# Rescheduled start-up and first-batch slots across all five engines of the cross-attention and ternary FFN kernel

A Trainium2 kernel in raw Bass, reviewed for correctness before it was run.

## The reference

~~~python
import numpy as np
import jax
import jax.numpy as jnp
def _softmax(x, axis=-1):
    return jax.nn.softmax(x, axis=axis)
def _gelu(x):
    return jax.nn.gelu(x, approximate=True)
def _silu(x):
    return jax.nn.silu(x)
def _sigmoid(x):
    return jax.nn.sigmoid(x)
def _layernorm(x, axis=-1, eps=1e-05):
    m = jnp.mean(x, axis=axis, keepdims=True)
    v = jnp.var(x, axis=axis, keepdims=True)
    return (x - m) / jnp.sqrt(v + eps)
def _scatter_add(tgt, idx, src, axis=0):
    return tgt.at[idx].add(src)
def _segment_sum(src, seg, n):
    return jax.ops.segment_sum(src, seg, n)
kernel_name = 'mk_xattn_ffn_d1_seqx_r4_453614'
def setup_inputs(seed: int=0):
    np.random.seed(seed)
    _w = jnp.asarray
    def _rec_inputs():
        import jax
        import jax.numpy as jnp
        _rk = jax.random.key(seed)
        x = -0.000125 + 0.9999 * jax.random.normal(jax.random.fold_in(_rk, 1), (8, 512, 512), jnp.float32)
        _lenS = 512 - jax.random.randint(jax.random.fold_in(_rk, 7), (8,), 0, max(1, 512 // 4) + 1, jnp.int32)
        _lenS2 = 64 - jax.random.randint(jax.random.fold_in(_rk, 8), (8,), 0, max(1, 64 // 4) + 1, jnp.int32)
        _ctx_2048P = jax.random.normal(jax.random.fold_in(_rk, 11), (8, 16, 512), jnp.float32)
        _ctx_2048c = jax.random.dirichlet(jax.random.fold_in(_rk, 511), 0.3 * jnp.ones((16,), jnp.float32), (8, 64))
        _ctx_2048t = jnp.einsum('bsk,bkd->bsd', _ctx_2048c, _ctx_2048P)
        _ctx_2048t = _ctx_2048t * jax.lax.rsqrt(jnp.mean(jnp.square(_ctx_2048t)) + 1e-12) * 0.953939
        ctx_2048 = -0.000514642 + 1.00011 * (_ctx_2048t + 0.3 * jax.random.normal(jax.random.fold_in(_rk, 611), (8, 64, 512), jnp.float32))
        _validS = jnp.arange(512)[None, :] < _lenS[:, None]
        _validS2 = jnp.arange(64)[None, :] < _lenS2[:, None]
        _causal = jnp.tril(jnp.ones((512, 512), dtype=bool))
        mask_BxS2_bk0 = jnp.logical_not(jnp.broadcast_to(_validS2[:, :], (8, 64)))
        return (x, ctx_2048, mask_BxS2_bk0)
    x, ctx_2048, mask_BxS2_bk0 = _rec_inputs()
    def _L0_xattn_setup():
        import jax, jax.numpy as jnp
        import numpy as np
        key = jax.random.key(seed)
        k1, k2, k3 = jax.random.split(key, 3)
        B, S, D, M = (8, 512, 512, 128)
        hidden_states = jax.random.normal(k1, (B, S, D), dtype=jnp.float32)
        memory_tokens = jax.random.normal(k2, (B, M, D), dtype=jnp.float32)
        memory_mask = jax.random.randint(k3, (B, M), 0, 2).astype(jnp.bool_)
        return {'hidden_states': hidden_states, 'memory_tokens': memory_tokens, 'memory_mask': memory_mask}
    _L0_xattn_all = _L0_xattn_setup()
    _L0_xattn_in = {k: v for k, v in _L0_xattn_all.items() if k in ()}
    del _L0_xattn_all
    def _L0_ffn_setup():
        import jax, jax.numpy as jnp
        import numpy as np
        EPS = 1e-08
        def _rmsnorm(x, g):
            return g * (x * jax.lax.rsqrt(jnp.mean(x * x, axis=-1, keepdims=True) + EPS))
        def _act_quant(x):
            scale = 127.0 / jnp.clip(jnp.max(jnp.abs(x), axis=-1, keepdims=True), 0.0001, None)
            y = jnp.clip(jnp.round(x * scale), -128, 127) / scale
            return x + jax.lax.stop_gradient(y - x)
        def _ternary_quant(w):
            s = jnp.mean(jnp.abs(w))
            wq = jnp.round(jnp.tanh(w / (s + EPS))) * jnp.arctanh(s)
            return w + jax.lax.stop_gradient(wq - w)
        def _linear_bit(x, w, g):
            xq = _act_quant(_rmsnorm(x, g))
            wq = _ternary_quant(w)
            return jnp.einsum('bsd,od->bso', xq, wq)
        key = jax.random.key(seed)
        k = jax.random.split(key, 4)
        B, S, D, H = (4, 512, 512, 2048)
        std_up = float(np.sqrt(2.0 / (D + H)))
        std_dn = float(np.sqrt(2.0 / (H + D)))
        return {'x': jax.random.normal(k[0], (B, S, D), dtype=jnp.float32), 'w1': jax.random.normal(k[1], (H, D), dtype=jnp.float32) * std_up, 'g1': jnp.ones((D,), dtype=jnp.float32), 'w2': jax.random.normal(k[2], (H, D), dtype=jnp.float32) * std_up, 'g2': jnp.ones((D,), dtype=jnp.float32), 'w3': jax.random.normal(k[3], (D, H), dtype=jnp.float32) * std_dn, 'g3': jnp.ones((H,), dtype=jnp.float32)}
    _L0_ffn_all = _L0_ffn_setup()
    _L0_ffn_in = {k: v for k, v in _L0_ffn_all.items() if k in ('w1', 'g1', 'w2', 'g2', 'w3', 'g3')}
    del _L0_ffn_all
    return {'x': x, 'ctx_2048': ctx_2048, 'mask_BxS2_bk0': mask_BxS2_bk0, 'L0_ffn_w1': _L0_ffn_in['w1'], 'L0_ffn_g1': _L0_ffn_in['g1'], 'L0_ffn_w2': _L0_ffn_in['w2'], 'L0_ffn_g2': _L0_ffn_in['g2'], 'L0_ffn_w3': _L0_ffn_in['w3'], 'L0_ffn_g3': _L0_ffn_in['g3']}
def reference(x, ctx_2048, mask_BxS2_bk0, L0_ffn_w1, L0_ffn_g1, L0_ffn_w2, L0_ffn_g2, L0_ffn_w3, L0_ffn_g3):
    import jax
    import jax.numpy as jnp
    def _L0_xattn_ref(hidden_states, memory_tokens, memory_mask):
        import jax, jax.numpy as jnp
        import numpy as np
        B, S, D = hidden_states.shape
        scale = 1.0 / jnp.sqrt(jnp.asarray(D, hidden_states.dtype))
        scores = jnp.einsum('bsd,bmd->bsm', hidden_states, memory_tokens) * scale
        neg_inf = jnp.asarray(-1e+30, scores.dtype)
        scores = jnp.where(memory_mask[:, None, :], scores, neg_inf)
        attn = jax.nn.softmax(scores, axis=-1)
        readout = jnp.einsum('bsm,bmd->bsd', attn, memory_tokens)
        valid_b = jnp.any(memory_mask, axis=-1)
        out = jnp.where(valid_b[:, None, None], readout, jnp.zeros_like(readout))
        return out
    def _L0_ffn_ref(x, w1, g1, w2, g2, w3, g3):
        import jax, jax.numpy as jnp
        import numpy as np
        EPS = 1e-08
        def _rmsnorm(x, g):
            return g * (x * jax.lax.rsqrt(jnp.mean(x * x, axis=-1, keepdims=True) + EPS))
        def _act_quant(x):
            scale = 127.0 / jnp.clip(jnp.max(jnp.abs(x), axis=-1, keepdims=True), 0.0001, None)
            y = jnp.clip(jnp.round(x * scale), -128, 127) / scale
            return x + jax.lax.stop_gradient(y - x)
        def _ternary_quant(w):
            s = jnp.mean(jnp.abs(w))
            wq = jnp.round(jnp.tanh(w / (s + EPS))) * jnp.arctanh(s)
            return w + jax.lax.stop_gradient(wq - w)
        def _linear_bit(x, w, g):
            xq = _act_quant(_rmsnorm(x, g))
            wq = _ternary_quant(w)
            return jnp.einsum('bsd,od->bso', xq, wq)
        swish = jax.nn.silu(_linear_bit(x, w1, g1))
        x_v = _linear_bit(x, w2, g2)
        h = swish * x_v
        return _linear_bit(h, w3, g3)
    x = x + _L0_xattn_ref(_layernorm(x, axis=-1), ctx_2048, mask_BxS2_bk0)
    x = x + _L0_ffn_ref(_layernorm(x, axis=-1), L0_ffn_w1, L0_ffn_g1, L0_ffn_w2, L0_ffn_g2, L0_ffn_w3, L0_ffn_g3)
    return x
_drawn_inputs = setup_inputs
def setup_inputs(seed=0):
    import zlib
    import numpy as np
    out = dict(_drawn_inputs(seed))
    spreads = {'L0_ffn_g1': (1.0, 0.2), 'L0_ffn_g2': (1.0, 0.2), 'L0_ffn_g3': (1.0, 0.2)}
    factors = {}
    for name, (base, spread) in spreads.items():
        noise = np.random.default_rng([zlib.crc32(name.encode()), seed]).standard_normal(out[name].shape)
        drawn = base * np.exp(spread * noise) if base else spread * noise
        out[name] = jnp.asarray(drawn.astype(out[name].dtype))
    for name, factor in factors.items():
        out[name] = (out[name] * factor).astype(out[name].dtype)
    return out
~~~

## The kernel before

This version passed the check below.

Parts that the change does not touch are left out, as marked.

~~~python
from contextlib import ExitStack
import concourse.bass as bass
from concourse import mybir
ALU = mybir.AluOpType
ACT = mybir.ActivationFunctionType
AX_X = mybir.AxisListType.X
F32 = mybir.dt.float32
BF16 = mybir.dt.bfloat16
I16 = mybir.dt.int16
U8 = mybir.dt.uint8
P = 128
NEG = 1e30
LN_EPS = 1e-5
RMS_EPS = 1e-8
ACT_MAX_FLOOR = 1e-4
QMAX = 127.0
MAGIC = 1.5 * 2.0 ** 23
CODE = 0x4000
def bit_ffn_xattn(nc, x, xT, ctx_rows, mask, maskT, w1T, w2T, w3T, g1, g2, g3, out):
    B, S, D = x.shape
    M = ctx_rows.shape[1]
    H = g3.shape[0]
    KD = D // P
    KH = H // P
    TPB = S // P
    NT = B * TPB
    NCH = 4
    CH = H // NCH
    HB = 8
    HALF = HB * P
    NHALF = H // HALF
    WC = 4
    WN = D * H // P // WC
    SPLIT = B // 2
    assert CH == 512 and KD * 2 == HB and TPB == 4 and 2 * M == P and D == 512
    with ExitStack() as ctx:
        def sb(name, shape, dt=F32):
            return ctx.enter_context(nc.sbuf_tensor(name, shape, dt))
        def ps(name, shape, dt=F32):
            return ctx.enter_context(nc.psum_tensor(name, shape, dt))
        def sem(name):
            return ctx.enter_context(nc.semaphore(name))
        X = sb("X", [P, NT * D])
        stageA = X[:, SPLIT * TPB * D:]
        stageB = sb("stageB", [P, KD * H])
        W1q = sb("W1q", [P, NCH, KD, CH], BF16)
        W2q = sb("W2q", [P, NCH, KD, CH], BF16)
        W3q = sb("W3q", [P, KH, D], BF16)
        xTs = sb("xTs", [P, KD, TPB, P])
        g12b = sb("g12b", [P, 2, D])
        g3b = sb("g3b", [P, H])
        ctxc = sb("ctxc", [M, D])
# ... lines 53 to 80 left out
        identb = sb("identb", [P, P], BF16)
        wabs = sb("wabs", [P, 3, WC])
        wsum = sb("wsum", [P, 3])
        ws = sb("ws", [P, 3])
# ... lines 85 to 104 left out
        NZ = 4
# ... lines 106 to 109 left out
        sg = [sb(f"sg{i}", [P, CH]) for i in range(2)]
        hp, gh, v3 = (stageB[:, i * H:(i + 1) * H] for i in range(3))
        q3T = stageB[:, 3 * H:3 * H + H // 2].bitcast(BF16).rearrange("p (k q) -> p k q", q=P)
        hss = sb("hss", [P, NHALF])
        hm = sb("hm", [P, NCH])
# ... lines 115 to 125 left out
        T = ps("T", [P, HB, P], BF16)
        DN = ps("DN", [P, D])
        R = [ps(f"R{i}", [P, D]) for i in range(2)]
# ... lines 129 to 138 left out
        s_gain3_in = sem("gain3_in")
        s_gains_in = sem("gains_in")
        s_ctxc_in = sem("ctxc_in")
        s_ctxr_in = sem("ctxr_in")
        s_xT_in = sem("xT_in")
        s_x_in = sem("x_in")
        s_w1_abs = sem("w1_abs")
        s_w2_abs = sem("w2_abs")
        s_w3_abs = sem("w3_abs")
        s_w_tot = sem("w_tot")
        s_w_totred = sem("w_totred")
# ... lines 150 to 152 left out
        s_w1_tanh = sem("w1_tanh")
        s_w2_tanh = sem("w2_tanh")
        s_w3_tanh = sem("w3_tanh")
        s_w1_q = sem("w1_q")
        s_w2_q = sem("w2_q")
        s_w3_q = sem("w3_q")
        s_coef_step = sem("coef_step")
        s_coef_arg = sem("coef_arg")
# ... lines 161 to 218 left out
        s_stored = sem("stored")
        w_in = [[sem(f"w{i + 1}_in_{k}") for k in range(WC)] for i in range(3)]
        def xtile(t):
            return X[:, bass.ds(t * D, D)]
# ... lines 223 to 225 left out
        W2f = W2q[:, :, :, :].rearrange("p c k n -> p (c k n)")
        W3f = W3q[:, :, :].rearrange("p k n -> p (k n)")
        block = ctx.enter_context(nc.Block())
        def batches(eng, slot):
            def four(b, **kw):
                for j in range(TPB):
                    slot(b, j, **kw)
            four(0, first=True, attn=True, prep=True)
            with eng.Fori(1, B - 2) as b:
                four(b, attn=True, prep=True)
            four(B - 2, attn=True)
            four(B - 1, last=True)
        def later(t, n=1):
            return not (isinstance(t, int) and t < n)
        @block.sync
        def _(sp):
            def load_ctxc(a):
                if later(a):
                    sp.wait_ge(s_cc_made, a)
                sp.dma_start(ctxc[:, :], ctx_rows[a]).then_inc(s_ctxc_in, 16)
            def load_ctxr(a):
                if later(a):
                    sp.wait_ge(s_ro_ps, 2 * a)
                for h in range(2):
                    sp.dma_start(ctxr[h * M:(h + 1) * M, :], ctx_rows[a]).then_inc(s_ctxr_in, 16)
            def load_xT(a):
                if later(a):
                    sp.wait_ge(s_scores_ps, a)
                sp.dma_start(xTs[:, :, :, :].rearrange("p k j q -> p (k j q)"), xT[a]).then_inc(s_xT_in, 16)
            def load_x(a):
                if later(a):
                    sp.wait_ge(s_x_in, a * 16)
                dst = X[:, bass.ds(a * (TPB * D), TPB * D)]
                sp.dma_start(dst, x[a].rearrange("(p j) d -> p (j d)", p=P)).then_inc(s_x_in, 16)
            def load_w(dst, w, k, landed):
                sp.dma_start(dst[:, k * WN:(k + 1) * WN], w[:, k * WN:(k + 1) * WN]).then_inc(landed, 16)
            def store(b, j, t):
                sp.wait_ge(s_x2_made, t + 1)
                dst = out[b].rearrange("(p j) d -> p j d", p=P)[:, j, :]
                sp.dma_start(dst, xtile(t)).then_inc(s_stored, 16)
            load_ctxc(0)
            load_xT(0)
            sp.dma_start(mask8[:, :], mask.partition_broadcast(P)).then_inc(s_mask_in, 16)
            sp.dma_start(mask8T[:, :], maskT).then_inc(s_mask_in, 16)
            load_x(0)
            for k in range(WC):
                load_w(stageA, w1T, k, w_in[0][k])
            load_ctxr(0)
            for k in range(WC):
                load_w(stageB[:, :], w2T, k, w_in[1][k])
            for i, g in enumerate((g1, g2)):
                sp.dma_start(g12b[:, i, :], g.partition_broadcast(P)).then_inc(s_gains_in, 16)
            load_ctxc(1)
            load_xT(1)
            load_x(1)
            sp.dma_start(g3b[:, :], g3.partition_broadcast(P)).then_inc(s_gain3_in, 16)
            load_ctxr(1)
            for k in range(WC):
                sp.wait_ge(s_w1_q, k + 1)
                load_w(stageA, w3T, k, w_in[2][k])
                if k < SPLIT - 2:
                    load_x(k + 2)
            sp.wait_ge(s_w3_q, WC)
            for a in range(SPLIT, B):
                load_x(a)
            def slot(b, j, first=False, last=False, attn=False, prep=False):
                if not (first and j < 2):
                    if j < 2:
                        store(b - 1, j + TPB - 2, b * TPB + j - 2)
                    else:
                        store(b, j - 2, b * TPB + j - 2)
                if prep and j == 0:
                    load_ctxc(b + 2)
                if prep and j == 1:
                    load_xT(b + 2)
                if prep and j == 3:
                    load_ctxr(b + 2)
            batches(sp, slot)
            for j in range(TPB - 2, TPB):
                store(B - 1, j, NT - TPB + j)
            sp.wait_ge(s_stored, 16 * NT)
        @block.gpsimd
        def _(pool):
            nc.gpsimd.memset(identf[:, :], 0.0).then_inc(s_ident_zero, 1)
            nc.gpsimd.memset(identb[:, :], 0.0).then_inc(s_ident_zero, 1)
            nc.gpsimd.memset(mhalf[:, :], -0.5).then_inc(s_const_mhalf, 1)
            pool.wait_ge(s_ident_zero, 2)
            for t, done in ((identf, s_ident_f), (identb, s_ident_b)):
                nc.gpsimd.affine_select(out=t[:, :], in_=t[:, :], compare_op=ALU.not_equal, fill=1.0, base=0,
                                        pattern=[[-1, P]], channel_multiplier=1).then_inc(done, 1)
            pool.wait_ge(s_const_mhalf, 1)
            def attention(a):
                pool.wait_ge(s_x_mv, a + 1)
                pool.nop(nofuse=True)
# ... lines 320 to 326 left out
                nc.gpsimd.tensor_scalar(rs[:, :], xrs[:, :], float(D) ** -0.5, 0.0, ALU.mult, ALU.add).then_inc(s_rs_made, 1)
            def stage_a_mean(t, j):
                pool.wait_ge(s_x1_made, t + 1)
                if later(t):
                    pool.wait_ge(s_a_ga, 2 * t)
                pool.nop(nofuse=True)
                nc.gpsimd.tensor_scalar(anm[:, :], x1sum[:, j:j + 1], -1.0 / D, 0.0, ALU.mult, ALU.add).then_inc(s_a_nm, 1)
            def stage_a_root(t):
                pool.wait_ge(s_a_vs, t + 1)
                pool.nop(nofuse=True)
# ... lines 337 to 376 left out
                    if later(t):
                        pool.wait_ge(s_t3_ps, NHALF * (t - 1) + h + 1)
                    pool.nop(nofuse=True)
                    nc.gpsimd.tensor_scalar(v3[:, h * HALF:(h + 1) * HALF], gh[:, h * HALF:(h + 1) * HALF],
                                            hf[:, :], MAGIC + CODE, ALU.mult, ALU.add).then_inc(s_v3_made, 1)
            steps = [0]
            def step(ins):
                steps[0] += 1
                ins.then_inc(s_coef_step, 1)
                pool.wait_ge(s_coef_step, steps[0])
            def arctanh_series(i):
                cols = slice(i, i + 1)
                sv, r, sq = ws[:, cols], ser[:, cols], sqr[:, cols]
                pool.wait_ge(s_w_mean, i + 1)
                nc.gpsimd.tensor_scalar(arg[:, 0, cols], sv, 1.0, 1.0, ALU.mult, ALU.add).then_inc(s_coef_arg, 1)
                nc.gpsimd.tensor_scalar(arg[:, 1, cols], sv, -1.0, 1.0, ALU.mult, ALU.add).then_inc(s_coef_arg, 1)
                step(nc.gpsimd.tensor_tensor(sq, sv, sv, ALU.mult))
                step(nc.gpsimd.tensor_scalar(r, sq, 1.0 / 17, 1.0 / 15, ALU.mult, ALU.add))
                for k in range(13, 0, -2):
                    step(nc.gpsimd.tensor_scalar(r, r, sq, 1.0 / k, ALU.mult, ALU.add))
                step(nc.gpsimd.tensor_scalar(low[:, cols], sv, 0.25, 1.0, ALU.is_lt, ALU.mult))
                step(nc.gpsimd.tensor_scalar(r, r, sv, low[:, cols], ALU.mult, ALU.mult))
                step(nc.gpsimd.tensor_scalar(high[:, cols], low[:, cols], -0.5, 0.5, ALU.mult, ALU.add))
            def arctanh_choice(c0, c1, n):
                cols = slice(c0, c1)
                r = ser[:, cols]
                pool.wait_ge(s_coef_ln, n)
                step(nc.gpsimd.tensor_tensor(lns[:, 0, cols], lns[:, 0, cols], lns[:, 1, cols], ALU.subtract))
                step(nc.gpsimd.tensor_tensor(high[:, cols], high[:, cols], lns[:, 0, cols], ALU.mult))
                step(nc.gpsimd.tensor_tensor(r, r, high[:, cols], ALU.add))
                nc.gpsimd.tensor_scalar(wc[:, cols], r, 1.0 / QMAX, 0.0, ALU.mult, ALU.add).then_inc(s_coef_ready, 1)
                pool.wait_ge(s_coef_ready, n)
            attention(0)
            arctanh_series(0)
            stage_a_mean(0, 0)
            stage_a_root(0)
            round_12(0)
            stage_a_mean(1, 1)
            stage_a_root(1)
            arctanh_series(1)
            arctanh_choice(0, 2, 1)
            stage_a_worth(0, 0)
            pool.wait_ge(s_gain3_in, 16)
            def slot(b, j, first=False, last=False, attn=False, prep=False):
                t = b * TPB + j
                ahead = not (last and j >= TPB - 2)
                if first and j == 0:
                    pool.wait_ge(s_w2_q, WC)
                gain_3(t, 0)
                gain_3(t, 1)
                if not (last and j == TPB - 1):
                    round_12(t + 1)
                    stage_a_worth(t + 1, (j + 1) % NZ)
                if ahead:
                    stage_a_mean(t + 2, (j + 2) % TPB)
                if attn and j == 0:
                    attention(b + 1)
                gain_3(t, 2)
                gain_3(t, 3)
                stage_h_root(t, j % NZ)
                if ahead:
                    stage_a_root(t + 2)
                round_3(t)
                if first and j == 1:
                    arctanh_series(2)
                    arctanh_choice(2, 3, 2)
            batches(pool, slot)
        @block.scalar
        def _(act):
            def attention_ccT(a):
                act.wait_ge(s_ccT_ps, a + 1)
                if later(a):
                    act.wait_ge(s_scores_ps, a)
                nc.scalar.copy(ccT[:, :, :].rearrange("p k m -> p (k m)"), R[0][:, 0:KD * M]).then_inc(s_ccT_made, 1)
            def attention_exp(a):
                act.wait_ge(s_rs_made, a + 1)
                act.wait_ge(s_sd_made, a + 1)
                if later(a):
                    act.wait_ge(s_probT_ps, a)
                for j in range(TPB):
                    nc.scalar.activation(prob[:, j, :], sd[:, j, :], ACT.Exp, scale=rs[:, j:j + 1],
                                         accum_out=psum_p[:, j:j + 1]).then_inc(s_prob_made, 1)
            def attention_probT(a):
                act.wait_ge(s_probT_ps, a + 1)
                nc.scalar.copy(probT[:, :, :].rearrange("p i q -> p (i q)"), R[0][:, 0:TPB // 2 * P])\
                    .then_inc(s_probT_made, 1)
            def stage_a_var(t):
                act.wait_ge(s_a_nm, t + 1)
                if later(t):
                    act.wait_ge(s_a_vk, t)
                nc.scalar.activation(junk_a[:, :], xtile(t), ACT.Square, bias=anm[:, :], accum_out=avs[:, :])\
                    .then_inc(s_a_vs, 1)
            def evac_12(t, q):
                act.wait_ge(s_t12_ps, t + 1)
                nc.scalar.activation(q12T[q][:, :, :].rearrange("p k q -> p (k q)"), Tint.rearrange("p k q -> p (k q)"),
                                     ACT.Copy, bias=-float(CODE)).then_inc(s_q12_made, 1)
            def evac_3(t, h):
                act.wait_ge(s_t3_ps, NHALF * t + h + 1)
                if later(t):
                    act.wait_ge(s_down_ps, t)
                nc.scalar.activation(q3T[:, h * HB:(h + 1) * HB, :].rearrange("p k q -> p (k q)"),
# ... lines 478 to 481 left out
                    act.wait_ge(s_a_sc, t + 1)
                if later(t) or n >= 2:
                    act.wait_ge(s_hp_made, NCH * t + n - 1)
                nc.scalar.activation(sg[n % 2][:, :], S1[n % 2][:, :], ACT.Silu, scale=asc[z][:, 0:1])\
                    .then_inc(s_silu_made, 1)
            def square(t, h):
                act.wait_ge(s_hp_made, NCH * t + (h + 1) * NCH // NHALF)
                if later(t):
                    act.wait_ge(s_h_sum, t)
                nc.scalar.activation(junk[:, h * HALF:(h + 1) * HALF], hp[:, h * HALF:(h + 1) * HALF], ACT.Square,
                                     accum_out=hss[:, h:h + 1]).then_inc(s_sq_made, 1)
            def weight_abs(i, src, k, done):
                act.wait_ge(w_in[i][k], 16)
                unused = (W1f, W2f, W3f)[i]
                nc.scalar.activation(unused[:, k * WN:(k + 1) * WN], src[:, k * WN:(k + 1) * WN], ACT.Abs,
                                     accum_out=wabs[:, i, k:k + 1]).then_inc(done, 1)
            def weight_tanh(i, src, k, done):
                act.wait_ge(s_w_inv, i + 1)
                chunk = src[:, k * WN:(k + 1) * WN]
                nc.scalar.activation(chunk, chunk, ACT.Tanh, scale=winv[:, i:i + 1]).then_inc(done, 1)
            def logs(c0, c1, n):
                act.wait_ge(s_coef_arg, 2 * c1)
                nc.scalar.activation(lns[:, :, c0:c1], arg[:, :, c0:c1], ACT.Ln).then_inc(s_coef_ln, 1)
            attention_ccT(0)
            weight_abs(0, stageA, 0, s_w1_abs)
            weight_abs(0, stageA, 1, s_w1_abs)
            attention_exp(0)
            weight_abs(0, stageA, 2, s_w1_abs)
            attention_probT(0)
            weight_tanh(0, stageA, 0, s_w1_tanh)
            weight_tanh(0, stageA, 1, s_w1_tanh)
            stage_a_var(0)
            weight_tanh(0, stageA, 2, s_w1_tanh)
            weight_tanh(0, stageA, 3, s_w1_tanh)
            for k in range(2, WC):
                weight_abs(1, stageB[:, :], k, s_w2_abs)
            stage_a_var(1)
            weight_tanh(1, stageB[:, :], 0, s_w2_tanh)
            evac_12(0, 0)
            weight_tanh(1, stageB[:, :], 1, s_w2_tanh)
            logs(0, 2, 1)
            def slot(b, j, first=False, last=False, attn=False, prep=False):
                t = b * TPB + j
                old = not (first and j == 0)
                for n in range(NCH):
                    silu(t, n, j % NZ)
                    if n < 2 and first and j == 0:
                        weight_tanh(1, stageB[:, :], n + 2, s_w2_tanh)
                    if n == 0 and attn and j == 0:
                        attention_ccT(b + 1)
                    if n == 1 and attn and j == 1:
                        attention_probT(b + 1)
                    if n >= 1 and first and j == 1:
                        weight_tanh(2, stageA, n - 1, s_w3_tanh)
                    if n in (1, 2) and old:
                        if n == 2:
                            square(t, 0)
                        evac_3(t - 1, n - 1)
                if not old:
                    square(t, 0)
                if not (last and j == TPB - 1):
                    evac_12(t + 1, (j + 1) % 2)
                square(t, 1)
                if first and j == 1:
                    weight_tanh(2, stageA, WC - 1, s_w3_tanh)
                if not (last and j >= TPB - 2):
                    stage_a_var(t + 2)
                if attn and j == 0:
                    attention_exp(b + 1)
                if first and j == 0:
                    for k in range(2, WC):
                        weight_abs(2, stageA, k, s_w3_abs)
                if first and j == 1:
                    logs(2, 3, 2)
            batches(act, slot)
            for h in range(NHALF):
                evac_3(NT - 1, h)
        @block.vector
        def _(dve):
            def attention_cc(a):
                dve.wait_ge(s_ctxc_in, 16 * (a + 1))
                nc.vector.bn_stats(cstat[:, :], ctxc[:, :]).then_inc(s_cc_stat, 1)
                dve.wait_ge(s_cc_stat, a + 1)
                dve.nop(nofuse=True)
                nc.vector.bn_aggr(cmean[:, :], cstat[:, :]).then_inc(s_cc_mean, 1)
                dve.wait_ge(s_cc_mean, a + 1)
                if later(a):
                    dve.wait_ge(s_ccT_ps, a)
                nc.vector.tensor_scalar(cc[:, :], ctxc[:, :], cmean[:, 0:1], mcol[:, bass.ds(a, 1)],
                                        ALU.subtract, ALU.mult).then_inc(s_cc_made, 1)
            def attention_xstat(a, tiles):
                if tiles[0] == 0:
                    dve.wait_ge(s_x_in, 16 * (a + 1))
                for j in tiles:
                    nc.vector.bn_stats(xstat[:, j, :], xtile(a * TPB + j)).then_inc(s_x_stat, 1)
                if tiles[-1] == TPB - 1:
                    dve.wait_ge(s_x_stat, TPB * (a + 1))
                    if later(a):
                        dve.wait_ge(s_x_ve, a)
                    dve.nop(nofuse=True)
                    for j in range(TPB):
                        ins = nc.vector.bn_aggr(xmv[:, j, :], xstat[:, j, :])
                    ins.then_inc(s_x_mv, 1)
            def attention_softmax(a):
                dve.wait_ge(s_scores_ps, a + 1)
                bias = mbias[:, bass.ds(a, 1), :].broadcast_to([P, TPB, M])
                nc.vector.tensor_tensor(sm[:, :, :], R[1][:, 0:TPB * M].rearrange("p (j m) -> p j m", j=TPB), bias,
                                        ALU.add).then_inc(s_scores_made, 1)
# ... lines 590 to 597 left out
            def attention_norm(a):
# ... lines 599 to 601 left out
                nc.vector.tensor_scalar(rval[:, :], rinv[:, :], valid[:, bass.ds(a, 1)], None, ALU.mult)\
                    .then_inc(s_rval_made, 1)
            def attention_x1(a, i):
                if i == 0:
                    dve.wait_ge(s_rval_made, a + 1)
# ... lines 607 to 612 left out
            def stage_a_gain(t):
# ... lines 614 to 616 left out
                for i in range(2):
                    nc.vector.scalar_tensor_tensor(out=ga[:, i, :], in0=xtile(t), scalar=anm[:, :], in1=g12b[:, i, :],
                                                   op0=ALU.add, op1=ALU.mult).then_inc(s_a_ga, 1)
            def stage_a_max(t):
                dve.wait_ge(s_a_ga, 2 * (t + 1))
                nc.vector.tensor_reduce(am[:, :], ga[:, :, :], AX_X, ALU.max, apply_absolute_value=True)\
                    .then_inc(s_a_am, 1)
            def stage_a_factor(t, q):
                dve.wait_ge(s_a_am, t + 1)
                dve.wait_ge(s_a_k, t + 1)
# ... lines 627 to 658 left out
            def result(t):
# ... lines 660 to 662 left out
                nc.vector.scalar_tensor_tensor(out=xt, in0=DN[:, :], scalar=hsc[:, :], in1=xt, op0=ALU.mult,
                                               op1=ALU.add).then_inc(s_x2_made, 1)
            def weight_abs(i, src, k, done):
                dve.wait_ge(w_in[i][k], 16)
                nc.vector.tensor_reduce(wabs[:, i, k:k + 1], src[:, k * WN:(k + 1) * WN], AX_X, ALU.add,
                                        apply_absolute_value=True).then_inc(done, 1)
            def weight_mean(i):
                n = i + 1
                dve.wait_ge(s_w_tot, n)
                nc.vector.tensor_reduce(wsum[:, i:n], DN[:, 0:WC], AX_X, ALU.add).then_inc(s_w_totred, 1)
                dve.wait_ge(s_w_totred, n)
                nc.vector.tensor_scalar(ws[:, i:n], wsum[:, i:n], 1.0 / (D * H), None, ALU.mult).then_inc(s_w_mean, 1)
                nc.vector.tensor_scalar(wse[:, i:n], wsum[:, i:n], 1.0 / (D * H), RMS_EPS, ALU.mult, ALU.add).then_inc(s_w_eps, 1)
                dve.wait_ge(s_w_eps, n)
                nc.vector.reciprocal(winv[:, i:n], wse[:, i:n]).then_inc(s_w_inv, 1)
            def weight_round(src, dst, k, done_tanh, done):
                dve.wait_ge(done_tanh, k + 1)
                nc.vector.tensor_scalar(dst[:, k * WN:(k + 1) * WN], src[:, k * WN:(k + 1) * WN], MAGIC, MAGIC,
                                        ALU.add, ALU.subtract).then_inc(done, 1)
            nc.vector.memset(ones[:, :], 1.0).then_inc(s_const_ones, 1)
            dve.wait_ge(s_mask_in, 32)
            nc.vector.tensor_copy(mcol[:, :], mask8T[:, :]).then_inc(s_mask_ready, 1)
            nc.vector.tensor_scalar(mbias[:, :, :].rearrange("p b m -> p (b m)"), mask8[:, :], NEG, -NEG,
                                    ALU.mult, ALU.add).then_inc(s_mask_ready, 1)
            nc.vector.tensor_copy(maskf[:, :, :].rearrange("p b m -> p (b m)"), mask8[:, :]).then_inc(s_mask_f, 1)
            dve.wait_ge(s_mask_ready, 2)
            attention_cc(0)
            dve.wait_ge(s_mask_f, 1)
            nc.vector.tensor_reduce(valid[:, :], maskf[:, :, :], AX_X, ALU.max).then_inc(s_valid_ready, 1)
            dve.wait_ge(s_valid_ready, 1)
            attention_xstat(0, range(TPB))
            attention_softmax(0)
            attention_norm(0)
            weight_abs(0, stageA, 3, s_w1_abs)
            weight_mean(0)
            weight_abs(1, stageB[:, :], 0, s_w2_abs)
            attention_x1(0, 0)
            weight_round(stageA, W1f, 0, s_w1_tanh, s_w1_q)
            weight_abs(1, stageB[:, :], 1, s_w2_abs)
            dve.wait_ge(s_gains_in, 32)
            stage_a_gain(0)
            stage_a_max(0)
            stage_a_factor(0, 0)
            weight_round(stageA, W1f, 1, s_w1_tanh, s_w1_q)
            weight_mean(1)
            attention_x1(0, 1)
            weight_round(stageB[:, :], W2f, 0, s_w2_tanh, s_w2_q)
            weight_round(stageA, W1f, 2, s_w1_tanh, s_w1_q)
            weight_round(stageA, W1f, 3, s_w1_tanh, s_w1_q)
            stage_a_gain(1)
            stage_a_max(1)
            stage_a_factor(1, 1)
            attention_cc(1)
            weight_round(stageB[:, :], W2f, 1, s_w2_tanh, s_w2_q)
            attention_xstat(1, range(TPB))
            def slot(b, j, first=False, last=False, attn=False, prep=False):
                t = b * TPB + j
                ahead = not (last and j >= TPB - 2)
                if not (first and j < 2):
                    result(t - 2)
                gate(t, 0)
                if first and j == 1:
                    weight_mean(2)
                if first and j == 0:
                    weight_round(stageB[:, :], W2f, 2, s_w2_tanh, s_w2_q)
                gate(t, 1)
                if first and j == 0:
                    weight_round(stageB[:, :], W2f, 3, s_w2_tanh, s_w2_q)
                if attn and j == 1:
                    attention_norm(b + 1)
                max_3(t, 0)
                if prep and j == 2:
                    attention_xstat(b + 2, (1,))
                if prep and j == 3:
                    attention_cc(b + 2)
                gate(t, 2)
                if first and j == 1:
                    weight_round(stageA, W3f, 0, s_w3_tanh, s_w3_q)
                max_3(t, 1)
                if attn and j == 0:
                    attention_softmax(b + 1)
                if prep and j == 0:
                    attention_xstat(b + 2, (0,))
                gate(t, 3)
                if first and j == 1:
                    weight_round(stageA, W3f, 1, s_w3_tanh, s_w3_q)
                max_3(t, 2)
                if ahead:
                    stage_a_gain(t + 2)
                max_3(t, 3)
                if ahead:
                    stage_a_max(t + 2)
                stage_h_factor(t, j % NZ, j % 2)
                if ahead:
                    stage_a_factor(t + 2, j % 2)
                if first and j == 0:
                    for k in range(2):
                        weight_abs(2, stageA, k, s_w3_abs)
                if first and j == 1:
                    for k in range(2, WC):
                        weight_round(stageA, W3f, k, s_w3_tanh, s_w3_q)
                    dve.wait_ge(s_coef_ready, 2)
                if not (first and j == 0):
                    worth_3(t - 1, (j + 1) % 2)
                if attn and j in (1, 2):
                    attention_x1(b + 1, j - 1)
                if prep and j == 3:
                    attention_xstat(b + 2, (2, 3))
            batches(dve, slot)
            result(NT - 2)
            dve.wait_ge(s_x2_made, NT - 1)
            worth_3(NT - 1, (NT - 1) % 2)
            result(NT - 1)
        @block.tensor
        def _(pe):
            pe.wait_ge(s_ident_f, 1)
            pe.wait_ge(s_ident_b, 1)
            pe.wait_ge(s_const_ones, 1)
            def attention_ccT(a):
                pe.wait_ge(s_cc_made, a + 1)
                if later(a):
                    pe.wait_ge(s_x1_made, TPB * a)
                pe.nop(nofuse=True)
                for k in range(KD):
                    mm = nc.tensor.transpose(R[0][:, k * M:(k + 1) * M], cc[:, k * P:(k + 1) * P], identf[0:M, 0:M])
                mm.then_inc(s_ccT_ps, 1)
            def attention_scores(a):
                pe.wait_ge(s_ccT_made, a + 1)
                pe.wait_ge(s_xT_in, 16 * (a + 1))
                for j in range(TPB):
                    for k in range(KD):
                        mm = nc.tensor.matmul(R[1][:, j * M:(j + 1) * M], xTs[:, k, j, :], ccT[:, k, :],
                                              start=(k == 0), stop=(k == KD - 1))
                mm.then_inc(s_scores_ps, 1)
            def attention_probT(a):
                pe.wait_ge(s_prob_made, TPB * (a + 1))
                for i in range(TPB // 2):
# ... lines 800 to 802 left out
            def attention_readout(a, i):
# ... lines 804 to 811 left out
                mm.then_inc(s_ro_ps, 1)
            def weight_total(i, done):
                pe.wait_ge(done, WC)
                if i > 0:
                    pe.wait_ge(s_w_totred, i)
                nc.tensor.matmul(DN[:, 0:WC], ones[:, :], wabs[:, i, :], start=True, stop=True).then_inc(s_w_tot, 1)
            def transpose_12(t):
                pe.wait_ge(s_v12_made, 2 * (t + 1))
# ... lines 820 to 828 left out
            def transpose_3(t, h, last=False):
                pe.wait_ge(s_v3_made, NHALF * t + h + 1)
                if h == 0:
                    pe.wait_ge(s_q12_made, t + 1 if last else t + 2)
                else:
                    pe.wait_ge(s_q3_made, NHALF * t + h)
                codes = lowhalf(v3[:, h * HALF:(h + 1) * HALF])
                for k in range(HB):
                    mm = nc.tensor.transpose(T[:, k, :], codes[:, k * P:(k + 1) * P], identb[:, :])
                mm.then_inc(s_t3_ps, 1)
            def up(t, n, q):
                if n == 0:
                    pe.wait_ge(s_q12_made, t + 1)
                for i, (bank, w, wq, done, used) in enumerate(((S1, W1q, s_w1_q, s_up1_ps, s_silu_made),
                                                               (S2, W2q, s_w2_q, s_up2_ps, s_hp_made))):
                    if later(t) or n >= 2:
                        pe.wait_ge(used, NCH * t + n - 1)
                    if not later(t):
                        pe.wait_ge(wq, n + 1)
                    for k in range(KD):
                        mm = nc.tensor.matmul(bank[n % 2][:, :], q12T[q][:, i * KD + k, :], w[:, n, k, :],
                                              start=(k == 0), stop=(k == KD - 1))
                    mm.then_inc(done, 1)
            def down(t):
                pe.wait_ge(s_q3_made, NHALF * (t + 1))
                if later(t):
                    pe.wait_ge(s_x2_made, t)
                for k in range(KH):
                    if not later(t) and k % (KH // WC) == 0:
                        pe.wait_ge(s_w3_q, k // (KH // WC) + 1)
                    mm = nc.tensor.matmul(DN[:, :], q3T[:, k, :], W3q[:, k, :], start=(k == 0), stop=(k == KH - 1))
                mm.then_inc(s_down_ps, 1)
            attention_ccT(0)
            attention_scores(0)
            attention_probT(0)
            weight_total(0, s_w1_abs)
            for i in range(2):
                attention_readout(0, i)
            transpose_12(0)
            weight_total(1, s_w2_abs)
            def slot(b, j, first=False, last=False, attn=False, prep=False):
                t = b * TPB + j
                old = not (first and j == 0)
                q = j % 2
                a = b + 1
                up(t, 0, q)
                if attn and j == 0:
                    attention_ccT(a)
                if first and j == 1:
                    weight_total(2, s_w3_abs)
                up(t, 1, q)
                if attn and j == 0:
                    attention_scores(a)
                if attn and j == 1:
                    attention_probT(a)
                if attn and j == 2:
                    attention_readout(a, 1)
                if old:
                    transpose_3(t - 1, 0)
                up(t, 2, q)
                if attn and j == 1:
                    attention_readout(a, 0)
                if old:
                    transpose_3(t - 1, 1)
                up(t, 3, q)
                if not (last and j == TPB - 1):
                    transpose_12(t + 1)
                if first and j == 1:
                    pe.wait_ge(s_w_totred, 3)
                if old:
                    down(t - 1)
            batches(pe, slot)
            for h in range(NHALF):
                transpose_3(NT - 1, h, last=True)
            down(NT - 1)
def kernel(**inputs):
    import numpy as np
    import concourse.bacc as bacc
    from concourse.bass_utils import run_bass_kernel_spmd
    P_ = 128
    x = np.asarray(inputs["x"])
    Bn, Sn, Dn = x.shape
    Tn = Sn // P_
    mask = np.asarray(inputs["mask_BxS2_bk0"])
    def blocks(w, chunks):
        K, N = w.shape
        w = w.reshape(K // P_, P_, chunks, N // chunks).transpose(1, 2, 0, 3)
        return np.ascontiguousarray(w).reshape(P_, K // P_ * N)
    arrays = {
# ... lines 918 to 924 left out
        "w3T": blocks(np.asarray(inputs["L0_ffn_w3"]).T, 1),
        "g1": np.ascontiguousarray(inputs["L0_ffn_g1"]),
        "g2": np.ascontiguousarray(inputs["L0_ffn_g2"]),
        "g3": np.ascontiguousarray(inputs["L0_ffn_g3"]),
    }
    nc = bacc.Bacc("TRN2", target_bir_lowering=False, num_devices=1)
    args = [nc.dram_tensor(f"in_{n}", a.shape, mybir.dt.from_np(a.dtype), kind="ExternalInput").ap()
            for n, a in arrays.items()]
    out = nc.dram_tensor("out_x2", (Bn, Sn, Dn), F32, kind="ExternalOutput").ap()
# ... lines 934 to 937 left out
~~~

## The change

The change shortens the start-up of the fused kernel, where weight quantization, the first attention block and the first FFN tiles compete for the same engines. The g1/g2 gains are loaded ahead of w2, and the w2 total and the logarithms move earlier. Work that tile 0 does not need at once (the second half of the batch 0 residual, the batch 1 statistics, the scaling of tile 1) moves into the first slot. The absolute sums of w3 are split three to ScalarE and one to VectorE, and its rounding is spread over the second slot. The arithmetic is meant to stay the same.

~~~diff
--- before.py
+++ after.py
@@ -270,12 +270,12 @@
             load_x(0)
             for k in range(WC):
                 load_w(stageA, w1T, k, w_in[0][k])
             load_ctxr(0)
+            for i, g in enumerate((g1, g2)):
+                sp.dma_start(g12b[:, i, :], g.partition_broadcast(P)).then_inc(s_gains_in, 16)
             for k in range(WC):
                 load_w(stageB[:, :], w2T, k, w_in[1][k])
-            for i, g in enumerate((g1, g2)):
-                sp.dma_start(g12b[:, i, :], g.partition_broadcast(P)).then_inc(s_gains_in, 16)
             load_ctxc(1)
             load_xT(1)
             load_x(1)
             sp.dma_start(g3b[:, :], g3.partition_broadcast(P)).then_inc(s_gain3_in, 16)
@@ -409,14 +409,14 @@
             attention(0)
             arctanh_series(0)
             stage_a_mean(0, 0)
             stage_a_root(0)
+            stage_a_mean(1, 1)
             round_12(0)
-            stage_a_mean(1, 1)
-            stage_a_root(1)
             arctanh_series(1)
             arctanh_choice(0, 2, 1)
             stage_a_worth(0, 0)
+            stage_a_root(1)
             pool.wait_ge(s_gain3_in, 16)
             def slot(b, j, first=False, last=False, attn=False, prep=False):
                 t = b * TPB + j
                 ahead = not (last and j >= TPB - 2)
@@ -428,18 +428,19 @@
                     round_12(t + 1)
                     stage_a_worth(t + 1, (j + 1) % NZ)
                 if ahead:
                     stage_a_mean(t + 2, (j + 2) % TPB)
-                if attn and j == 0:
-                    attention(b + 1)
+                if first and j == 1:
+                    arctanh_series(2)
                 gain_3(t, 2)
                 gain_3(t, 3)
                 stage_h_root(t, j % NZ)
                 if ahead:
                     stage_a_root(t + 2)
+                if attn and j == 0:
+                    attention(b + 1)
                 round_3(t)
                 if first and j == 1:
-                    arctanh_series(2)
                     arctanh_choice(2, 3, 2)
             batches(pool, slot)
         @block.scalar
         def _(act):
@@ -514,20 +515,23 @@
             weight_tanh(0, stageA, 2, s_w1_tanh)
             weight_tanh(0, stageA, 3, s_w1_tanh)
             for k in range(2, WC):
                 weight_abs(1, stageB[:, :], k, s_w2_abs)
+            weight_tanh(1, stageB[:, :], 0, s_w2_tanh)
+            logs(0, 2, 1)
+            evac_12(0, 0)
             stage_a_var(1)
-            weight_tanh(1, stageB[:, :], 0, s_w2_tanh)
-            evac_12(0, 0)
             weight_tanh(1, stageB[:, :], 1, s_w2_tanh)
-            logs(0, 2, 1)
             def slot(b, j, first=False, last=False, attn=False, prep=False):
                 t = b * TPB + j
                 old = not (first and j == 0)
                 for n in range(NCH):
                     silu(t, n, j % NZ)
                     if n < 2 and first and j == 0:
                         weight_tanh(1, stageB[:, :], n + 2, s_w2_tanh)
+                    if n == 1 and first and j == 0:
+                        for k in range(2):
+                            weight_abs(2, stageA, k, s_w3_abs)
                     if n == 0 and attn and j == 0:
                         attention_ccT(b + 1)
                     if n == 1 and attn and j == 1:
                         attention_probT(b + 1)
@@ -548,10 +552,9 @@
                     stage_a_var(t + 2)
                 if attn and j == 0:
                     attention_exp(b + 1)
                 if first and j == 0:
-                    for k in range(2, WC):
-                        weight_abs(2, stageA, k, s_w3_abs)
+                    weight_abs(2, stageA, 2, s_w3_abs)
                 if first and j == 1:
                     logs(2, 3, 2)
             batches(act, slot)
             for h in range(NHALF):
@@ -704,18 +707,14 @@
             stage_a_max(0)
             stage_a_factor(0, 0)
             weight_round(stageA, W1f, 1, s_w1_tanh, s_w1_q)
             weight_mean(1)
-            attention_x1(0, 1)
+            attention_cc(1)
             weight_round(stageB[:, :], W2f, 0, s_w2_tanh, s_w2_q)
             weight_round(stageA, W1f, 2, s_w1_tanh, s_w1_q)
             weight_round(stageA, W1f, 3, s_w1_tanh, s_w1_q)
             stage_a_gain(1)
-            stage_a_max(1)
-            stage_a_factor(1, 1)
-            attention_cc(1)
             weight_round(stageB[:, :], W2f, 1, s_w2_tanh, s_w2_q)
-            attention_xstat(1, range(TPB))
             def slot(b, j, first=False, last=False, attn=False, prep=False):
                 t = b * TPB + j
                 ahead = not (last and j >= TPB - 2)
                 if not (first and j < 2):
@@ -724,11 +723,14 @@
                 if first and j == 1:
                     weight_mean(2)
                 if first and j == 0:
                     weight_round(stageB[:, :], W2f, 2, s_w2_tanh, s_w2_q)
+                    stage_a_max(1)
+                    stage_a_factor(1, 1)
                 gate(t, 1)
                 if first and j == 0:
                     weight_round(stageB[:, :], W2f, 3, s_w2_tanh, s_w2_q)
+                    attention_x1(0, 1)
                 if attn and j == 1:
                     attention_norm(b + 1)
                 max_3(t, 0)
                 if prep and j == 2:
@@ -741,27 +743,30 @@
                 max_3(t, 1)
                 if attn and j == 0:
                     attention_softmax(b + 1)
                 if prep and j == 0:
+                    if first:
+                        attention_xstat(1, range(TPB))
                     attention_xstat(b + 2, (0,))
                 gate(t, 3)
                 if first and j == 1:
                     weight_round(stageA, W3f, 1, s_w3_tanh, s_w3_q)
                 max_3(t, 2)
                 if ahead:
                     stage_a_gain(t + 2)
+                if first and j == 1:
+                    weight_round(stageA, W3f, 2, s_w3_tanh, s_w3_q)
                 max_3(t, 3)
                 if ahead:
                     stage_a_max(t + 2)
+                if first and j == 1:
+                    weight_round(stageA, W3f, 3, s_w3_tanh, s_w3_q)
                 stage_h_factor(t, j % NZ, j % 2)
                 if ahead:
                     stage_a_factor(t + 2, j % 2)
                 if first and j == 0:
-                    for k in range(2):
-                        weight_abs(2, stageA, k, s_w3_abs)
-                if first and j == 1:
-                    for k in range(2, WC):
-                        weight_round(stageA, W3f, k, s_w3_tanh, s_w3_q)
+                    weight_abs(2, stageA, 3, s_w3_abs)
+                if first and j == 1:
                     dve.wait_ge(s_coef_ready, 2)
                 if not (first and j == 0):
                     worth_3(t - 1, (j + 1) % 2)
                 if attn and j in (1, 2):
@@ -863,21 +868,21 @@
             attention_probT(0)
             weight_total(0, s_w1_abs)
             for i in range(2):
                 attention_readout(0, i)
+            weight_total(1, s_w2_abs)
             transpose_12(0)
-            weight_total(1, s_w2_abs)
             def slot(b, j, first=False, last=False, attn=False, prep=False):
                 t = b * TPB + j
                 old = not (first and j == 0)
                 q = j % 2
                 a = b + 1
                 up(t, 0, q)
                 if attn and j == 0:
                     attention_ccT(a)
+                up(t, 1, q)
                 if first and j == 1:
                     weight_total(2, s_w3_abs)
-                up(t, 1, q)
                 if attn and j == 0:
                     attention_scores(a)
                 if attn and j == 1:
                     attention_probT(a)
~~~

## The check

The check is the build for the chip, then a run in the instruction-level simulator with its race detector on. The run must end, and the outputs must be finite and agree with the reference within bounds. The ways it can end:

A. it passes
B. a data race: two accesses to the same memory (SBUF, PSUM or DRAM) that nothing orders, a PSUM bank conflict among them
C. a semaphore race: a wait that different increments can meet, or an increment or clear that is not ordered with a wait and can change what the wait sees
D. deadlock or hang: instructions wait on each other for ever, whether the build finds the cycle, the simulator stops, or the run times out
E. NaN or inf turns up in an output or on the way
F. wrong values: finite, but they differ from the reference by more than the check allows
G. a read of memory that was never written or still holds another tile's data, or an access out of bounds
H. the build refuses the kernel: no space, an operand or instruction that the hardware rules do not allow, or a check of the builder such as low-precision accumulation
I. the chip stops the program with an error

## The review, before the run

**Moved residual, `attention_x1(0, 1)` (highest risk).** It used to run in the VectorE prologue. It now runs in slot (0,0), after `gate(t, 1)` and `weight_round(stageB[:, :], W2f, 3, ...)`. What waits for it is `s_x1_made`.

- The pool's `stage_a_mean` waits for `s_x1_made` at `t + 1`, so the count is one per tile and four per batch. `attention_x1(0, 0)` supplies 2 and `attention_x1(0, 1)` supplies the other 2.
- Pool `stage_a_mean(0)` and `stage_a_mean(1)` need 1 and 2, which `attention_x1(0, 0)` covers.
- TensorE slot (0,0) runs `up(0, 0)`, then `attention_ccT(1)`, then `up(0, 1)`. `attention_ccT(1)` has `later(1)` true, so `pe.wait_ge(s_x1_made, TPB * a)` asks for 4.
- VectorE reaches `attention_x1(0, 1)` only after `gate(0, 1)`. The body of `gate` is not shown, but it combines `sg[1]` with `S2[1]`, so it must wait for `silu(0, 1)` and the second `s_up2_ps`. Both come from `up(0, 1)`.

This closes a ring. TensorE holds `up(0, 1)` behind `s_x1_made >= 4`. VectorE holds the third and fourth increments behind `gate(0, 1)`, which needs `up(0, 1)`. Engine streams run in program order, so neither side can step around the other.

ScalarE does not break the ring. After `silu(0, 0)` and `weight_tanh(1, ..., 2)` it enters `attention_ccT(1)` and waits for `s_ccT_ps >= 2`, which TensorE has not issued. The pool waits for `s_w2_q >= 4`, and the fourth rounding also sits after `gate(0, 1)`. SP waits for `s_w3_q` before its later loads.

In every later batch, both halves of `attention_x1(b, ·)` run in slots j = 1 and 2 of batch b-1, before `attention_ccT(b + 1)`. Only the first slot has the cycle. The old prologue position satisfied the count before the slot began.

**Other moves, checked as far as the stall and beyond.**

- `anm`: `stage_a_mean(1)` overwrites it after `s_a_ga >= 2`. The ScalarE reader `stage_a_var(0)` is covered because `stage_a_root(0)`, earlier on the pool, waits for `s_a_vs >= 1`. Safe.
- `ga`: `stage_a_max(1)` moves into the slot but still waits for `s_a_ga >= 4`. `stage_a_gain(2)` follows it, behind the wait for `s_a_am >= 2` in `stage_a_factor(1, 1)`, which `stage_a_max(1)` increments. Safe.
- `stage_a_factor(1, 1)` needs `s_a_k >= 2` from `stage_a_root(1)`. That needs `stage_a_var(1)`, which ScalarE runs after `evac_12(0, 0)` and before slot 0. No cycle.
- `logs(0, 2, 1)` needs `s_coef_arg >= 4`, from `arctanh_series(1)` after `round_12(0)`. Neither depends on ScalarE work behind the logs. Safe.
- `weight_total(1)` before `transpose_12(0)`: `DN` is guarded by `s_w_totred >= 1`, and `T` is not involved. Safe.
- `attention_cc(1)` needs `s_ctxc_in >= 32` and `s_ccT_ps >= 1`. The load needs only `s_cc_made >= 1`. Safe.
- `s_gains_in`: two DMAs give 32 and the wait is 32. `g12b` has no earlier user. Safe.
- `s_w3_abs`: ScalarE does chunks 0, 1, 2 and VectorE does 3, so four increments against `WC`. Each waits for its own `w_in[2][k]`, and SP loads chunk k only after `s_w1_q >= k + 1`. Safe.
- `W3f` as scratch for Abs: rounding starts only after `s_w3_tanh`, which follows the total of all four sums. Safe.
- `weight_round` for w3 keeps order 0 to 3, so the `s_w3_q` counts still match the waits in `down(0)`.
- Shapes, dtypes, buffers and formulas are unchanged, so nothing suggests a build refusal, NaN or wrong values.

**Least trusted place:** `attention_x1(0, 1)` placed after `gate(t, 1)`, against `pe.wait_ge(s_x1_made, TPB * a)` in `attention_ccT(1)`. The only escape would be a `gate(0, 1)` that does not wait for `up(0, 1)`, and that would read an unwritten bank.

A 3%, B 2%, C 1%, D 92%, E 0.5%, F 0.5%, G 0.5%, H 0.3%, I 0.2%

Forecast: D

## The result

The version deadlocked.

~~~text
DeadlockException: Deadlock detected!
simulate(): machine quiescent with 5 timeline(s) still parked — deadlock:
  core 0 I-1262: parked on SemWait { wait: SyncWait { sync_type: semaphore, id: 136, ant_name: Some("ccT_ps"), wait_mode: sem_ge_imm, wait_value: Some(2), wait_reg: None }, receive_overhead_ns: 4 }
  core 0 I-2016: parked on SemWait { wait: SyncWait { sync_type: semaphore, id: 170, ant_name: Some("silu_made"), wait_mode: sem_ge_imm, wait_value: Some(2), wait_reg: None }, receive_overhead_ns: 11 }
  core 0 I-3261: parked on SemWait { wait: SyncWait { sync_type: semaphore, id: 153, ant_name: Some("x1_made"), wait_mode: sem_ge_imm, wait_value: Some(4), wait_reg: None }, receive_overhead_ns: 12 }
  core 0 I-333: parked on SemWait { wait: SyncWait { sync_type: semaphore, id: 127, ant_name: Some("w2_q"), wait_mode: sem_ge_imm, wait_value: Some(4), wait_reg: None }, receive_overhead_ns: 8 }
  core 0 I-92: parked on SemWait { wait: SyncWait { sync_type: semaphore, id: 128, ant_name: Some("w3_q"), wait_mode: sem_ge_imm, wait_value: Some(4), wait_reg: None }, receive_overhead_ns: 0 }
  Core 0: DVE waits for ACT, ACT waits for PE, PE waits for DVE.
  The program has branches, so an instruction said to be still to come may never run.
  Core 0: DVE is stuck at I-2016 (EventSemaphore, just before kernel.py:642): silu_made (Sem170) is 1 and must be >= 2. ACT I-1265 (Activation, kernel.py:486) would add 1, but comes 2 instructions after I-1262, where ACT is stuck; 62 more instructions would add to it.
  Core 0: ACT is stuck at I-1262 (EventSemaphore, just before kernel.py:451): ccT_ps (Sem136) is 1 and must be >= 2. PE I-3265 (Matmult, kernel.py:792) would add 1, but comes 4 instructions after I-3261, where PE is stuck; 2 more instructions would add to it.
  Core 0: PE is stuck at I-3261 (EventSemaphore, just before kernel.py:792): x1_made (Sem153) is 2 and must be >= 4. DVE I-2021 (TensorScalarPtr, kernel.py:614) would add 1, but comes 3 instructions after I-2016, where DVE is stuck; 13 more instructions would add to it.
  Core 0: PL is stuck at I-333 (EventSemaphore, just before kernel.py:365): w2_q (Sem127) is 3 and must be >= 4. DVE I-2019 (TensorScalarPtr, kernel.py:683) would add 1, but comes 2 instructions after I-2016, where DVE is stuck.
  Core 0: SP is stuck at I-92 (EventSemaphore, just before kernel.py:259): w3_q (Sem128) is 0 and must be >= 4. DVE I-2111 (TensorScalarPtr, kernel.py:683) would add 1, but comes 55 instructions after I-2016, where DVE is stuck; 3 more instructions would add to it.
~~~

## The repair

A later version passed the same check. Against the failing version:

~~~diff
--- before.py
+++ after.py
@@ -569,18 +569,20 @@
                 nc.vector.bn_aggr(cmean[:, :], cstat[:, :]).then_inc(s_cc_mean, 1)
                 dve.wait_ge(s_cc_mean, a + 1)
                 if later(a):
                     dve.wait_ge(s_ccT_ps, a)
                 nc.vector.tensor_scalar(cc[:, :], ctxc[:, :], cmean[:, 0:1], mcol[:, bass.ds(a, 1)],
                                         ALU.subtract, ALU.mult).then_inc(s_cc_made, 1)
             def attention_xstat(a, tiles):
                 if tiles[0] == 0:
                     dve.wait_ge(s_x_in, 16 * (a + 1))
+                    if later(a):
+                        dve.wait_ge(s_x_mv, a)
                 for j in tiles:
                     nc.vector.bn_stats(xstat[:, j, :], xtile(a * TPB + j)).then_inc(s_x_stat, 1)
                 if tiles[-1] == TPB - 1:
                     dve.wait_ge(s_x_stat, TPB * (a + 1))
                     if later(a):
                         dve.wait_ge(s_x_ve, a)
                     dve.nop(nofuse=True)
                     for j in range(TPB):
                         ins = nc.vector.bn_aggr(xmv[:, j, :], xstat[:, j, :])
@@ -702,18 +704,19 @@
             attention_x1(0, 0)
             weight_round(stageA, W1f, 0, s_w1_tanh, s_w1_q)
             weight_abs(1, stageB[:, :], 1, s_w2_abs)
             dve.wait_ge(s_gains_in, 32)
             stage_a_gain(0)
             stage_a_max(0)
             stage_a_factor(0, 0)
             weight_round(stageA, W1f, 1, s_w1_tanh, s_w1_q)
             weight_mean(1)
+            attention_x1(0, 1)
             attention_cc(1)
             weight_round(stageB[:, :], W2f, 0, s_w2_tanh, s_w2_q)
             weight_round(stageA, W1f, 2, s_w1_tanh, s_w1_q)
             weight_round(stageA, W1f, 3, s_w1_tanh, s_w1_q)
             stage_a_gain(1)
             weight_round(stageB[:, :], W2f, 1, s_w2_tanh, s_w2_q)
             def slot(b, j, first=False, last=False, attn=False, prep=False):
                 t = b * TPB + j
                 ahead = not (last and j >= TPB - 2)
@@ -723,19 +726,18 @@
                 if first and j == 1:
                     weight_mean(2)
                 if first and j == 0:
                     weight_round(stageB[:, :], W2f, 2, s_w2_tanh, s_w2_q)
                     stage_a_max(1)
                     stage_a_factor(1, 1)
                 gate(t, 1)
                 if first and j == 0:
                     weight_round(stageB[:, :], W2f, 3, s_w2_tanh, s_w2_q)
-                    attention_x1(0, 1)
                 if attn and j == 1:
                     attention_norm(b + 1)
                 max_3(t, 0)
                 if prep and j == 2:
                     attention_xstat(b + 2, (1,))
                 if prep and j == 3:
                     attention_cc(b + 2)
                 gate(t, 2)
                 if first and j == 1:
~~~

## Which parts matter

Each of these was run through the same check:

- only the part of the repair at lines 578 to 578 (from `for j in tiles:`) of the failing version: deadlocked, as before
- only the part of the repair at lines 711 to 711 (from `attention_cc(1)`) of the failing version: failed with a data race ("PsumBankConflict: PSUM bank conflict (core 0): DVE READ(R1) and the earlier PE WRITE(R1) both use PSUM bank 7, partitions 0-31, and nothing orders them: the earlier instruction is PE instruction #72 and engine DVE is only synchronized with PE instructions through #56. Two engines may not access one 2048-byte PSUM bank within the same 32-partition quadrant at the same time, reads included and whether or not their bytes overlap (here partitions 0-127 on PE and 0-127 on DVE): the bank is one single-ported RAM per partition and the hardware does not arbitrat")
- only the part of the repair at lines 732 to 732 (from `attention_x1(0, 1)`) of the failing version: deadlocked, as before
- the repair without its part at lines 578 to 578 (from `for j in tiles:`) of the failing version: failed with a data race ("RaceCondition: Single-core race (core 0) / WRITE(xstat) without proper synchronization with prior op READ(xstat) which is DVE instruction #72, but this WRITE is only synchronized with DVE instructions through #71. / Prior Instruction I-2045 : DVE BNStatsAggregate out=[dt.float32@xmv_set:[[8, 128], [1, 2]]] in=[dt.float32@xstat_set:[[24, 128], [1, 6]]] ")
- the repair without its part at lines 711 to 711 (from `attention_cc(1)`) of the failing version: deadlocked, as before
- the repair without its part at lines 732 to 732 (from `attention_x1(0, 1)`) of the failing version: failed with a data race ("PsumBankConflict: PSUM bank conflict (core 0): DVE READ(R1) and the earlier PE WRITE(R1) both use PSUM bank 7, partitions 0-31, and nothing orders them: the earlier instruction is PE instruction #72 and engine DVE is only synchronized with PE instructions through #56. Two engines may not access one 2048-byte PSUM bank within the same 32-partition quadrant at the same time, reads included and whether or not their bytes overlap (here partitions 0-127 on PE and 0-127 on DVE): the bank is one single-ported RAM per partition and the hardware does not arbitrat")

## Why

**The fault.** The change moves `attention_x1(0, 1)` from the VectorE prologue into slot (0,0), below `gate(t, 1)`. That call supplies the third and fourth increments of `s_x1_made`. Code order per engine in slot (0,0):

- VectorE: `gate(0, 1)`, then `weight_round(..., 3, ...)`, then `attention_x1(0, 1)`.
- ScalarE: `silu(0, 0)`, `weight_tanh(1, ..., 2)`, `attention_ccT(1)`, then `silu(0, 1)`.
- TensorE: `up(0, 0)`, `attention_ccT(1)`, then `up(0, 1)`.

TensorE stops in `attention_ccT(1)` at `pe.wait_ge(s_x1_made, TPB * a)`: the value is 2 and 4 is needed. Both missing increments lie behind VectorE's `gate(0, 1)`, which waits for `silu_made` >= 2. `silu(0, 1)`, which would give the second, lies behind ScalarE's `attention_ccT(1)`, which waits for `ccT_ps` >= 2. Those transposes lie behind TensorE's own wait. This is the tool's "DVE waits for ACT, ACT waits for PE, PE waits for DVE."

The other two engines are victims. The pool waits for the fourth `s_w2_q`, which follows `gate(0, 1)`. SP waits for `s_w3_q` >= 4, whose roundings come in slot (0,1).

**A second fault, hidden behind the first.** In slot (0,0), `attention_xstat(1, range(TPB))` now stands directly before `attention_xstat(b + 2, (0,))`. The second call writes `xstat[:, 0, :]` after waiting only for `s_x_in`, a load. Nothing makes it wait for the `bn_aggr` reads of batch 1. VectorE never reached this point in the failing run.

**The repair.**

- Line 711 puts `attention_x1(0, 1)` back after `weight_mean(1)` in the prologue, so `s_x1_made` reaches 4 without any slot work. Alone it takes the run past the deadlock, but that run then fails with the bank conflict described next; without it the deadlock stays.
- Line 732 deletes the copy in the slot. Alone it still deadlocks, since nothing then gives increments 3 and 4 before slot work that TensorE itself holds up. Without it the call runs twice. TensorE, released by the first call, writes R1 with nothing to order that write against the second call's read, and the check reports the bank 7 conflict. The writer is most likely `attention_scores(1)`, the next code there that writes `R[1]`.
- Line 578 adds `dve.wait_ge(s_x_mv, a)`. `s_x_mv` is incremented by the last `bn_aggr` of each batch, so the wait orders the new writes after the old reads. Alone it leaves the deadlock; without it the run fails with the `xstat` race. It has no part in the deadlock.

All three parts are needed: the first two together move the call back, and the third adds an ordering wait. Removing TensorE's wait instead would be wrong (not run): it protects R until batch 0's residual has read it.

**Not settled.** The body of `gate` and most of that of `attention_x1` are left out. Whether moving ScalarE's `attention_ccT(1)` below `silu(0, 1)` would change anything is not run; TensorE would still hold `up(0, 1)` behind the same wait. The other moves in the change remain in the passing version.

## On a chip

The deadlock would hang a chip as well: by the code, each of the three engines waits in its own stream for an increment that another holds back. The Trainium skill's page "Debugging Trainium Hangs" names unsatisfiable semaphore waits as a cause of kernel hangs. Whether the hidden `xstat` overwrite would give wrong data on a chip is not shown.

## The review in hindsight

The forecast was right. The step that decided it was putting a number on `pe.wait_ge(s_x1_made, TPB * a)`, 4 for batch 1, and then asking where increments 3 and 4 stand in VectorE's order relative to `gate(t, 1)`. It also predicted the pool's wait on `s_w2_q`.

The review drew the ring between TensorE and VectorE and rightly said that ScalarE "does not break the ring", naming its wait for `s_ccT_ps >= 2`. The reported ring runs through that wait: `silu(0, 1)` is held behind ScalarE's `attention_ccT(1)`.

One flaw is real, in "Other moves, checked as far as the stall and beyond". The list omits the moved `attention_xstat(1, range(TPB))`. The code shows that call now directly followed by `attention_xstat(b + 2, (0,))`, which reuses `xstat` after a wait on `s_x_in` alone. A run of the repair without its added wait failed there, so fixing only the named deadlock would not have passed.

## What to carry to other kernels

When a producer is moved later in an engine's stream, list every wait on its semaphore with its numeric value. Then check that nothing now ahead of the producer depends on work behind one of those waits, through a third engine too. When a move brings two uses of one scratch buffer together, look for a wait that orders the new write after the old read, even on the same engine. A deadlock stops the run before later faults can show, so review the rest of the moves as if it were already fixed.
